# A change to a kernel

A Trainium2 kernel in raw Bass. Each change is traced through the code before it is run; then its result is given, and at the end why.

## The inputs

From the reference program:

~~~python
kernel_name = 'mk_gnn_ffn_d2_gnn_r32_da4e1a'
~~~

The reference program's inputs, by name, type and shape:

~~~text
x: float32 [96, 1024]
src: int32 [1632]
dst: int32 [1632]
edge_type_5: int32 [1632]
L0_gnn_edge_type_weights: float32 [4]
L0_gnn_wq: float32 [1024, 1024]
L0_gnn_bq: float32 [1024]
L0_gnn_wk: float32 [1024, 1024]
L0_gnn_bk: float32 [1024]
L0_gnn_wv: float32 [1024, 1024]
L0_gnn_bv: float32 [1024]
L0_gnn_wiq: float32 [1024, 1024]
L0_gnn_biq: float32 [1024]
L0_gnn_wik: float32 [1024, 1024]
L0_gnn_bik: float32 [1024]
L0_gnn_wiv: float32 [1024, 1024]
L0_gnn_biv: float32 [1024]
L0_gnn_wo: float32 [1024, 1024]
L0_gnn_bo: float32 [1024]
L0_ffn_W_exp: float32 [1024, 4096]
L0_ffn_b_exp: float32 [4096]
L0_ffn_up_weights: float32 [12, 2048, 2, 2]
L0_ffn_up_bias: float32 [4096]
L0_ffn_down_weights: float32 [12, 2048, 2, 2]
L0_ffn_W_con: float32 [4096, 1024]
L0_ffn_b_con: float32 [1024]
L0_ffn_down_bias: float32 [1024]
L1_gnn_rms_w: float32 [1024]
L1_gnn_W_down: float32 [1024, 256]
L1_gnn_Wl: float32 [256, 256]
L1_gnn_Wr: float32 [256, 256]
L1_gnn_att: float32 [4, 64]
L1_gnn_W_up: float32 [256, 1024]
L1_ffn_weight: float32 [1024, 1024]
L1_ffn_disha: float32 [64, 1024]
~~~

## The kernel

This version passes the check below. Parts that the changes do not touch are left out, as marked.

~~~python
from contextlib import ExitStack
import concourse.bass as bass
from concourse import mybir
F32 = mybir.dt.float32
F32R = mybir.dt.float32r
I32 = mybir.dt.int32
BF16 = mybir.dt.bfloat16
ALU = mybir.AluOpType
ACT = mybir.ActivationFunctionType
AX = mybir.AxisListType
P = 128
BANK = 512
T = 96
D = 1024
KD = D // P
HID = 4096
HEADS, HD = 16, 64
E = 1632
ET = (E + P - 1) // P
# ... lines 20 to 24 left out
SLOTS = 3
SLAB = 4096
STAGES = 6
GRP = 64
NT = HID // P
BIG = 1.0e30
LN_EPS, RMS_EPS = 1e-5, 1e-6
GNN = ["q", "k", "iq", "ik", "v", "iv", "o"]
# ... lines 33 to 39 stand in the diff
NSPLIT = 3
STREAM = GNN_SLABS + EXP_SLABS + CON_SLABS
def slot_of(slab):
    return slab % SLOTS if slab < STREAM else (2, 0)[slab - STREAM]
def split_parts(slab):
    if slab < GNN_SLABS:
        return (0, 0, 2, 1, 0, 0, 1, 1, 3, 3, 2, 1, 3, 3)[slab]
    return 3 if slab == STREAM else PARTS
def split_no(slab, part):
    return sum(split_parts(i) for i in range(slab)) + min(part, split_parts(slab) if slab < STREAM + 2 else 0)
# ... lines 50 to 55 left out
def program(nc, A, out):
    with ExitStack() as ctx:
        def sb(name, shape, dt=F32):
            return ctx.enter_context(nc.sbuf_tensor(name, shape, dt))
        def sem(name):
            return ctx.enter_context(nc.semaphore(name))
        ring = sb("ring", [P, SLOTS, SLAB])
# ... lines 63 to 65 left out
        bcs = sb("bcs", [T, D])
# ... lines 67 to 71 left out
        dst_hot = sb("dst_hot", [P, ET, T], F32R)
        loop_hot = sb("loop_hot", [T, T], F32R)
        src_live = sb("src_live", [P, ET, T])
# ... lines 75 to 77 left out
        code = sb("code", [P, ET])
        later = sb("later", [P, ET])
        live = sb("live", [P, ET])
        stands = sb("stands", [P, ET])
        live_code = sb("live_code", [P, ET])
# ... lines 83 to 106 left out
        e_lo = sb("e_lo", [P, LT, H1])
        pooled = sb("pooled", [P, T])
# ... lines 109 to 154 stand in the diff
            ("lr_lo", [T, 2 * G1], F32R),
            ("alpha", [T, 2 * H1, T], F32),
# ... lines 157 to 163 stand in the diff
        fmv, fm_hiv, fm_lov = ([f[:, i, :].rearrange("p (k t) -> p k t", t=T) for i in range(n)]
                               for f, n in ((fm, 3), (fm_hi, 2), (fm_lo, 2)))
        sfm = [small_fm[:, i, :].rearrange("p (k t) -> p k t", t=T) for i in range(3)]
# ... lines 167 to 173 stand in the diff
        down_in, up_in = sem("down_in"), sem("up_in")
# ... lines 175 to 186 stand in the diff
        xT_turned, xT_ready = sem("xT_turned"), sem("xT_ready")
# ... lines 188 to 194 stand in the diff
        shifted, exped = sem("shifted"), sem("exped")
        probs_ready = sem("probs_ready")
# ... lines 197 to 200 left out
        up1_done, up1_read = sem("up1_done"), sem("up1_read")
        up2_turned, up2_fm = sem("up2_turned"), sem("up2_fm")
        up2_done, up2_read0, up2_read1 = sem("up2_done"), sem("up2_read0"), sem("up2_read1")
        act_turned, act_biased, act_fm = sem("act_turned"), sem("act_biased"), sem("act_fm")
        dn1_done, dn1_read0, dn1_read1 = sem("dn1_done"), sem("dn1_read0"), sem("dn1_read1")
# ... lines 206 to 219 left out
        up_done = sem("up_done")
        fin_done, fin_ready = sem("fin_done"), sem("fin_ready")
# ... lines 222 to 231 stand in the diff
            return (ET - 1, 1, P, src_live[:, ET - 1:ET, :]), (ET, 1, T, ident[0:T, None, 0:T])
        def spread_low(engine, c, t0, n, w, hot):
            k = (t0 - 4 * c) * H1
            return engine.tensor_tensor(
# ... lines 236 to 241 stand in the diff
        @block.sync
# ... lines 243 to 280 stand in the diff
            sp.dma_start(ring[:, 0, 2048:3072].rearrange("p (k n) -> p k n", k=2)[:, :, G1:], A["w_r"]).then_inc(down_in, 16)
            sp.wait_ge(lo_ready, split_no(STREAM - SLOTS + 1, PARTS - 1) + 1)
            sp.dma_start(ring[:, 1, 0:2048], A["w_up"]).then_inc(up_in, 16)
            sp.dma_start(ring[0:64, 1, 2048:3072], A["disha"]).then_inc(up_in, 16)
            sp.dma_start(ring[64:128, 1, 2048:3072], A["disha"]).then_inc(up_in, 16)
            sp.wait_ge(lo_ready, split_no(STREAM - 1, PARTS - 1) + 1)
            sp.dma_start(ring[:, 2, :], A["stream"][STREAM]).then_inc(slab_in[2], 16)
            sp.wait_ge(lr_done, 1)
            sp.dma_start(ring[:, 0, :], A["stream"][STREAM + 1]).then_inc(slab_in[0], 16)
            for n in range(2):
                sp.wait_ge(fin_ready, n + 1)
                sp.dma_start(out[:, n * BANK:(n + 1) * BANK], xc[:, n * BANK:(n + 1) * BANK]).then_inc(out_done, 16)
# ... lines 293 to 310 stand in the diff
            nc.gpsimd.affine_select(out=ident[:], in_=ident[:], compare_op=ALU.not_equal, fill=1.0, base=0,
                                    pattern=[[-1, P]], channel_multiplier=1).then_inc(consts, 1)
            def root(n):
                pool.wait_ge(var_ready, n)
                nc.gpsimd.tensor_tensor(rstd[:], mv[:, 1:2], minus_half[:], ALU.pow).then_inc(rstd_ready, 1)
            root(1)
# ... lines 317 to 320 left out
            nc.gpsimd.memset(after[:], 1.0).then_inc(pool_step, 1)
            pool.wait_ge(pool_step, 3)
            nc.gpsimd.affine_select(out=after[:], in_=after[:], compare_op=ALU.is_gt, fill=0.0, base=0,
# ... lines 324 to 394 stand in the diff
            pool.wait_ge(rms_ready, 1)
            nc.gpsimd.tensor_tensor(rms[:], rms[:], rstd[:], ALU.mult).then_inc(rms_ready, 1)
            for c in range(3):
# ... lines 398 to 400 left out
                spread_low(nc.gpsimd, c, *groups(c)[0]).then_inc(rhs_lo_ready, 1)
            root(4)
        @block.scalar
        def _(act):
            act.dma_start(edge_cols[:], A["edge_cols"]).then_inc(edge_in, 16)
            act.dma_start(by_feature[:], A["by_feature"]).then_inc(small_in, 16)
            act.dma_start(etw[:], A["etw"].broadcast_to([T, 4])).then_inc(small_in, 16)
# ... lines 408 to 430 left out
            for j in range(6):
                for n in range(2):
# ... lines 433 to 441 left out
                    to, result = tok[:, j % 2, n * BANK:(n + 1) * BANK], bank[2 * (j % 2) + n][0:T, :]
                    if j in (0, 1, 4):
                        act.wait_ge(rstd_ready, 1)
                        nc.scalar.mul(to, result, rstd[:]).then_inc(tok_ready[j], 1)
                    else:
                        nc.scalar.copy(to, result).then_inc(tok_ready[j], 1)
# ... lines 448 to 454 left out
            def evac_up1(m):
                act.wait_ge(up1_done, m + 1)
                for h in range(2):
                    take_step(by_group, m, 6, h, nc.scalar.copy).then_inc(up1_read, 1)
            for n in range(EXP_SLABS):
# ... lines 460 to 463 left out
                act.wait_ge(part_used, PARTS * (GNN_SLABS + n + 1))
# ... lines 465 to 467 left out
                    act.wait_ge(rstd_ready, 2)
                nc.scalar.mul(tok[:, n % 2, 0:BANK], bank[n % 4][0:T, :], rstd[:]).then_inc(exp_tok, 1)
# ... lines 470 to 476 stand in the diff
            def gelu(c):
                act.wait_ge(act_biased, c + 1)
                g = B1[:, 4 * c:4 * c + 4, :]
                nc.scalar.activation(g, g, ACT.Gelu).then_inc(act_fm, 1)
            def evac_dn1(m):
                act.wait_ge(dn1_done, m + 1)
                take_step(by_group, m, STEP[m], 0, nc.scalar.copy).then_inc(dn1_read0, 1)
            for c in range(8):
                gelu(c)
                if c >= 6:
# ... lines 487 to 492 stand in the diff
                    split_until(GNN_SLABS + EXP_SLABS + c - 2, 3)
                act.wait_ge(dn2_done, c + 1)
                nc.scalar.copy(z_hi[:, 4 * c:4 * c + 4, :],
                               bank[(6, 2)[c % 2]][:, 0:4 * T].rearrange("p (r t) -> p r t", t=T)).then_inc(dn2_read0, 1)
                if c >= 1:
                    split_until(GNN_SLABS + EXP_SLABS + c - 1, 3 if c == 1 else 2)
# ... lines 499 to 501 left out
            nc.scalar.mul(lr_hi[:], bank[7][0:T, :], rms[:]).then_inc(lr_split, 1)
            act.wait_ge(lr_split, 2)
            nc.scalar.mul(tok[:, 1, 0:BANK], bank[7][0:T, :], rms[:]).then_inc(lr_ready, 1)
            for i in range(8):
# ... lines 506 to 510 left out
                nc.scalar.mul(small_fm[:, i % 2, 0:w], bank[i % 4][:, 0:w], 0.2).then_inc(z_scaled, 1)
            act.wait_ge(pair_shift, 1)
            nc.scalar.activation(alpha[:, 0:H1, :], alpha[:, 0:H1, :], ACT.Exp).then_inc(pair_exp, 1)
            split_until(STREAM + 2, 0)
        @block.tensor
        def _(pe):
            def part(i, c, lhs, dst, first, last):
# ... lines 518 to 525 left out
                for k in range(2):
# ... lines 527 to 531 left out
                    if split:
                        nc.tensor.matmul(b, lhs[1][:, tile, :], hi[:, cols], start=start, stop=False)
                        nc.tensor.matmul(b, lhs[1][:, tile, :], lo[:, cols], start=False, stop=False)
                        mm = nc.tensor.matmul(b, lhs[2][:, tile, :], hi[:, cols], start=False, stop=stop)
                    else:
                        mm = nc.tensor.matmul(b, lhs[0][:, tile, :], raw[:, cols], start=start, stop=stop)
# ... lines 538 to 541 left out
            def turn8(src, done, half_ready=None, before=0):
                for c in range(2):
                    if half_ready is not None:
                        pe.wait_ge(half_ready, before + c + 1)
                    for k in range(4):
                        mm = nc.tensor.transpose(bank[4 + c][:, k * T:(k + 1) * T],
# ... lines 548 to 552 left out
            def half(j, n, lhs, parts=range(PARTS)):
# ... lines 554 to 560 left out
            def probs_turn(g):
                pe.wait_ge(probs_ready, g + 1)
                for c in (2 * g, 2 * g + 1):
                    for i in range(4):
                        mm = nc.tensor.transpose(bank[4 + c][0:T, i * T:(i + 1) * T], S3[:, 4 * c + i, :],
# ... lines 566 to 570 left out
            for j in range(6):
# ... lines 572 to 588 left out
                half(j, 1, inputs[j], range(0, 2))
# ... lines 590 to 592 left out
                half(j, 1, inputs[j], range(2, 3))
                if j == 5:
# ... lines 595 to 602 stand in the diff
                    for t in range(ET):
                        mm = nc.tensor.matmul(bank[7][0:T, 0:T], dst_hot[:, t, :].bitcast(F32), src_hot[:, t, :],
                                              start=(t == 0), stop=(t == ET - 1))
                    mm.then_inc(counts_done, 1)
                if j == 4:
                    pe.wait_ge(fm_ready[3], 2)
                    pe.wait_ge(counts_read, 1)
                    for c in range(2):
                        if c == 1:
                            turn(4)
                        for par in range(2):
                            for i in range(4):
                                k = 4 * c + i
                                mm = nc.tensor.matmul(bank[SCORE[c][par]][0:T, i * T:(i + 1) * T],
                                                      fmv[2][64 * par:64 * par + 64, k, :],
                                                      fmv[0][64 * par:64 * par + 64, k, :], start=True, stop=True)
                            mm.then_inc(scores_done, 1)
            for c in range(2):
                pe.wait_ge(tok_ready[5], c + 1)
                pe.wait_ge(probsT_ready, 4)
                for k in range(4 * c, 4 * c + 4):
                    for par in range(2):
                        h = 2 * k + par
                        mm = nc.tensor.matmul(bank[2 + c][64 * par:64 * par + 64, (k - 4 * c) * T:(k - 4 * c + 1) * T],
                                              tok[:, 1, h * HD:(h + 1) * HD], PT[:, par * 8 + k, :],
                                              start=True, stop=True)
                mm.then_inc(attended, 1)
# ... lines 630 to 643 left out
            def exp_turn(n):
                pe.wait_ge(exp_tok, n + 1)
                if n >= 2:
                    pe.wait_ge(exp_fm, n - 1)
                for k in range(4):
# ... lines 649 to 658 stand in the diff
                if m == 0:
# ... lines 660 to 666 stand in the diff
                    exp_turn(n - 1)
                if n >= 3 and n % 2:
# ... lines 669 to 671 left out
            def turn4(c, src, b, done):
                for i in range(4 * c, 4 * c + 4):
                    mm = nc.tensor.transpose(b[:, (i - 4 * c) * T:(i - 4 * c + 1) * T], src[0:T, i * P:(i + 1) * P],
                                             ident[0:T, 0:T])
                mm.then_inc(done, 1)
            pe.wait_ge(up1_read, 8)
            pe.wait_ge(composed, 2)
            def up2(m):
                pe.wait_ge(up2_fm, max(2 * m + 2, 6 * (m % 2)))
# ... lines 681 to 687 stand in the diff
                if c >= 6:
                    pe.wait_ge(up2_fm, c - 5)
                turn4(c, U, bank[UPT[c]], up2_turned)
# ... lines 691 to 696 left out
            def dn1(m):
                pe.wait_ge(act_fm, 2 * m + 2)
                if STEP[m] == 2:
                    pe.wait_ge(act_biased, 6)
# ... lines 701 to 709 stand in the diff
                    pe.wait_ge(act_biased, c - 5)
                turn4(c, V, bank[UPT[c]], act_turned)
# ... lines 712 to 714 left out
                dn1(m)
            pe.wait_ge(dn1_read0, 4)
# ... lines 717 to 729 stand in the diff
                slab = GNN_SLABS + EXP_SLABS + s
                for parts in (range(0, 1), range(1, 2), range(2, 4)):
                    for k in range(2):
                        for c in parts:
                            n = split_no(slab, c)
                            pe.wait_ge(lo_ready, n + 1)
# ... lines 736 to 739 left out
                            mm = nc.tensor.matmul(b, z_lo[:, 4 * s + c, :], hi, start=False, stop=(c == 3))
                            if k == 1:
                                mm.then_inc(part_used, 1)
                            elif c == 3:
                                mm.then_inc(con_half, 1)
# ... lines 745 to 770 left out
            for m in range(2):
                for k in range(KD):
                    mm = nc.tensor.matmul(bank[6][:, m * T:(m + 1) * T], small[:, k * G1 + m * P:k * G1 + (m + 1) * P],
# ... lines 774 to 776 left out
            for k in range(2):
                mm = nc.tensor.matmul(bank[7][0:T, :], sfm[2][:, k, :], small[:, 2048 + k * 512:2048 + (k + 1) * 512],
# ... lines 779 to 782 left out
            def messages(c):
                w = min(BANK, EL - c * BANK)
                for f in range(2):
# ... lines 786 to 788 left out
                    for half, rows in enumerate((lr_hi, lr_lo)):
                        if half == 1 and i == 0:
                            pe.wait_ge(lr_split, 2)
                        for side, hot in enumerate((src_by_node, dst_by_node)):
                            mm = nc.tensor.matmul(bank[i % 4][:, 0:w], rows[:, side * G1 + f * P:side * G1 + (f + 1) * P],
# ... lines 794 to 796 left out
            def logits(c):
# ... lines 798 to 802 left out
                for t in range(4 * c, min(4 * c + 4, LT)):
                    w = P if t < ET else T
                    for f in range(2):
                        mm = nc.tensor.matmul(bank[(5, 7)[c % 2]][0:w, t * H1:(t + 1) * H1],
# ... lines 807 to 809 left out
            def spread(c):
# ... lines 811 to 813 left out
                for t in range(4 * c, min(4 * c + 4, LT)):
                    w, dst = (P, dst_hot[:, t, :]) if t < ET else (T, loop_hot[:])
# ... lines 816 to 869 left out
        def _(dve):
            steps = [0]
            def step(ins):
                steps[0] += 1
                ins.then_inc(dve_step, 1)
                dve.wait_ge(dve_step, steps[0])
# ... lines 876 to 899 left out
            def take_xT(t0, split, scale=None):
                for c in range(2):
                    dve.wait_ge(xT_turned, t0 + c + 1)
                    src = bank[4 + c][:, 0:4 * T].rearrange("p (k t) -> p k t", t=T)
# ... lines 904 to 911 left out
            def take_turn(j, dst, split=None):
                for c in range(2):
                    dve.wait_ge(turned[j], c + 1)
                    src = bank[4 + c][:, 0:4 * T].rearrange("p (k t) -> p k t", t=T)
                    ks = slice(4 * c, 4 * c + 4)
                    b = bias_fm[:, BIAS[j], ks, None].broadcast_to([P, 4, T])
                    ins = nc.vector.tensor_tensor(dst[:, ks, :], src, b, ALU.add)
# ... lines 919 to 942 left out
            nc.vector.tensor_tensor(dst_hot[:], dst_col[:, :, None].broadcast_to([P, ET, T]), nodes,
                                    ALU.is_equal).then_inc(hot_made, 1)
# ... lines 945 to 956 left out
            nc.vector.tensor_tensor(src_hot[:], src_col[:, :, None].broadcast_to([P, ET, T]), nodes,
                                    ALU.is_equal).then_inc(hot_made, 1)
            step(nc.vector.tensor_scalar(live[:], later[:], 0.0, None, ALU.is_equal))
            step(nc.vector.tensor_scalar(code[:], type_col, 0.0, 4.0, ALU.is_equal, ALU.mult))
# ... lines 961 to 968 stand in the diff
                                                op0=ALU.max, op1=ALU.add))
            step(nc.vector.tensor_copy(mtmp[:, 0, :], bank[6][0:T, 0:T]))
            step(nc.vector.tensor_scalar(mtmp[:, 1, :], mtmp[:, 0, :], 0.0, 4.0, ALU.is_equal, ALU.mult))
            step(nc.vector.tensor_tensor(mtmp[:, 1, :], mtmp[:, 1, :], ident[0:T, 0:T], ALU.mult))
            step(nc.vector.tensor_tensor(mtmp[:, 0, :], mtmp[:, 0, :], mtmp[:, 1, :], ALU.add))
# ... lines 974 to 979 left out
            nc.vector.tensor_scalar(absent[:], count[:], 0.0, -BIG, ALU.is_equal, ALU.mult).then_inc(counts_read, 1)
            sub_until(9, 1)
            dve.wait_ge(part_used, PARTS * 6)
            take_turn(3, fmv[0])
            sub_until(10, 2)
            def take_scores(c):
                for par in range(2):
                    dve.wait_ge(scores_done, 2 * c + par + 1)
                    at = (par * 8 + c * 4) * T
                    nc.vector.scalar_tensor_tensor(out=S[:, at:at + 4 * T].rearrange("p (h t) -> p h t", t=T),
# ... lines 990 to 992 left out
                                                   op0=ALU.mult, op1=ALU.add).then_inc(scores_read, 1)
# ... lines 994 to 1005 left out
            for g in range(2):
# ... lines 1007 to 1010 left out
                nc.vector.tensor_tensor(sl, sl, den[:, 8 * g:8 * g + 8, None].broadcast_to([T, 8, T]),
                                        ALU.mult).then_inc(probs_ready, 1)
# ... lines 1013 to 1026 left out
            dve.wait_ge(biased, 1)
            for n in range(2):
                cols = slice(n * BANK, (n + 1) * BANK)
                dve.wait_ge(part_used, PARTS * (13 + n))
                step(nc.vector.tensor_tensor(x[:, cols], x[:, cols], bank[n][0:T, :], ALU.add))
                st = nc.vector.bn_stats(stats[:, n, :], x[:, cols])
                if n == 0:
                    sub_until(14, 2)
            step(st)
# ... lines 1036 to 1068 stand in the diff
            evac_up2(3)
            def evac_dn1(m):
                dve.wait_ge(dn1_done, m + 1)
                take_step(by_group, m, STEP[m], 1, nc.vector.tensor_copy).then_inc(dn1_read1, 1)
            for c in range(8):
                dve.wait_ge(act_turned, c + 1)
                nc.vector.tensor_tensor(B1[:, 4 * c:4 * c + 4, :],
                                        bank[UPT[c]][:, 0:4 * T].rearrange("p (k t) -> p k t", t=T),
                                        upb[:, 4 * c:4 * c + 4, None].broadcast_to([P, 4, T]), ALU.add).then_inc(act_biased, 1)
# ... lines 1078 to 1082 left out
            def split_dn2(c):
                dve.wait_ge(dn2_read0, c + 1)
                nc.vector.tensor_tensor(z_lo[:, 4 * c:4 * c + 4, :],
                                        bank[(6, 2)[c % 2]][:, 0:4 * T].rearrange("p (r t) -> p r t", t=T),
                                        z_hi[:, 4 * c:4 * c + 4, :].bitcast(F32), ALU.subtract).then_inc(dn2_read1, 1)
            sub_until(CON, 2)
            for c in range(8):
                dve.wait_ge(dn2_turned, c + 1)
                if c == 0:
                    dve.wait_ge(dn1_done, 4)
# ... lines 1093 to 1102 left out
            split_dn2(7)
            sub_until(CON + 7, 0)
            sub_until(STREAM, 0)
# ... lines 1106 to 1111 stand in the diff
                step(nc.vector.tensor_tensor(x[:, cols], x[:, cols], bank[n][0:T, :], ALU.add))
                st = nc.vector.bn_stats(stats[:, n, :], x[:, cols])
            step(st)
            center()
            dve.wait_ge(centered, 6)
# ... lines 1117 to 1121 left out
            nc.vector.tensor_scalar(ms[:], ms[:], RMS_EPS, None, ALU.add).then_inc(ms_ready, 1)
# ... lines 1123 to 1143 left out
            def weigh(c):
                dve.wait_ge(e_done, c + 1)
                for t0, n, w, hot in groups(c):
                    logits = bank[(5, 7)[c % 2]][0:w, t0 * H1:(t0 + n) * H1]
                    high, low = (e[0:w, t0:t0 + n, :].rearrange("p t h -> p (t h)") for e in (e_hi, e_lo))
# ... lines 1149 to 1197 left out
            nc.vector.tensor_reduce(pooled[:], xT[:, :, :].rearrange("p k t -> p t k"), AX.X, ALU.add).then_inc(xT_ready, 1)
            sub_until(STREAM + 2, 0)
            for n in range(2):
# ... lines 1201 to 1204 left out
                nc.vector.scalar_tensor_tensor(out=xc[:, cols], in0=bank[2 + n][0:T, :], scalar=rstd[:],
                                               in1=x[:, cols], op0=ALU.mult, op1=ALU.add).then_inc(fin_ready, 1)
def lay_out(i):
# ... lines 1208 to 1217 left out
    con = a["L0_ffn_W_con"].reshape(GRP, NT, 2, D).transpose(2, 0, 1, 3).reshape(P, NT, D)
    slabs += [con[:, 4 * s:4 * s + 4].reshape(P, SLAB) for s in range(CON_SLABS)]
    slabs += halves(a["L1_ffn_weight"].T)
    def coefs(w):
# ... lines 1222 to 1231 stand in the diff
        return np.concatenate([v, np.full(EP - E, -1, v.dtype)])
    att = np.zeros((P, 2, H1), np.float32)
    for h in range(H1):
        att[64 * (h % 2):64 * (h % 2) + 64, h // 2, h] = a["L1_gnn_att"].reshape(H1, 64)[h]
# ... lines 1236 to 1254 left out
def kernel(**inputs):
# ... lines 1256 to 1259 left out
    A = {k: nc.dram_tensor(f"in_{k}", v.shape, mybir.dt.from_np(v.dtype), kind="ExternalInput").ap()
# ... lines 1261 to 1265 left out
~~~

## The check

Each version is built for the chip and then run in the instruction-level simulator with its race detector on. The run must end, and the outputs must be finite and agree with the reference within bounds. A version can fail by a data race, a semaphore race, a deadlock, NaN or inf, wrong values, a read of memory that it has not written, or a refusal by the build. The simulator fills memory that was never written with NaN and refuses most reads of bytes that still belong to an earlier tile. The race detector takes semaphore waits and drains, with what follows from them, as order. Queue order serves between TensorE's matmuls and transposes, except in the row-tile case below; on another engine it does not order a compute instruction's write after an earlier compute instruction's read, whatever the distance. It also counts as data races, when nothing orders them, two engines on one PSUM bank and 32-partition quadrant, reads included; two matmuls from different row tiles of one tiling mode into one bank and quadrant; and two Pool instructions in which different Q7 cores both read or both write the same 16 partitions, the cores being counted from each operand's start partition. A wait on an engine's compute instruction covers its earlier compute instructions. Most reads of SBUF or PSUM bytes last written under another tensor's name are refused, padding included.

## Change 1, to the kernel above

~~~diff
--- before.py
+++ after.py
@@ -33,7 +33,7 @@
 GNN_SLABS = 2 * len(GNN)
 EXP_SLABS = 8
 CON_SLABS = 8
-STAGED = 24
+EARLY = NT * (2 ** STAGES - 2)
 FEATS = 7 * KD + 2 * NT + 2 * H1
 PARTS = 4
 PART = SLAB // PARTS
@@ -109,46 +109,46 @@
         def phase(*tensors):
             with ExitStack() as space:
                 return [space.enter_context(nc.sbuf_tensor(name, shape, dt)) for name, shape, dt in tensors]
-        MIX = (("low{}", [P, NT, P], F32), ("high{}", [P, NT, P], F32))
-        def mixes(n):
-            return [(name.format(n), shape, dt) for name, shape, dt in MIX]
-        mix_low, mix_high, stage, ends, after, fm, fm_hi, fm_lo = phase(
-            *mixes(1),
-            ("stage", [P, HID], F32),
+        MIX = (("up_low{}", [P, NT, GRP]), ("early0{}", [P, EARLY]), ("early1{}", [P, EARLY]),
+               ("up_high{}", [P, NT, GRP]), ("dn_low{}", [P, NT, GRP]), ("dn_high{}", [P, NT, GRP]))
+        def mixes(n, skip=0):
+            return [(name.format(n), shape, F32) for name, shape in MIX[skip:]]
+        up_low, early0, early1, up_high, dn_low, dn_high, ends, after, fm, fm_hi, fm_lo = phase(
+            *mixes(""),
             ("ends", [P, 2, EP], F32),
             ("after", [P, EP], BF16),
             ("fm", [P, 3, KD * T], F32),
             ("fm_hi", [P, 2, KD * T], F32R),
             ("fm_lo", [P, 2, KD * T], F32R))
+        mix = (up_low, up_high, dn_low, dn_high)
+        early = (early0, early1)
         keys, dst_bc = ends[:, 0, :], ends[:, 1, :]
         junk = dst_bc.bitcast(BF16)[:, 0:EP]
-        _, _, _, src_hot, dst_code, S3 = phase(
+        *_, src_hot, dst_code, S3 = phase(
             *mixes("_1b"),
-            ("stage_1b", [P, HID], F32),
             ("src_hot", [P, ET, T], F32),
             ("dst_code", [P, ET, T], F32),
             ("scores", [T, HEADS, T], F32))
-        _, _, _, PT = phase(
+        *_, PT = phase(
             *mixes("_1c"),
-            ("stage_1c", [P, HID], F32),
             ("probs_by_source", [T, HEADS, T], F32))
-        _, _, V, B0, B1, U, cur_even, cur_odd = phase(
+        *_, B0, B1, U, bias2 = phase(
             *mixes("_2"),
-            ("V", [P, HID], F32),
             ("B0", [P, NT, T], F32),
             ("B1", [P, NT, T], F32),
             ("U", [P, HID], F32),
-            ("cur_even", [P, NT * 32], F32),
-            ("cur_odd", [P, NT * 16], F32))
-        by_node, _, z_lo, z_hi = phase(
-            ("by_node", [P, 2, NT * GRP], F32),
-            ("high_2b", [P, NT, P], F32),
+            ("bias2", [T, D], F32))
+        V, by_node = phase(
+            ("V", [P, HID], F32),
+            ("by_node", [P, 2, NT * GRP], F32))
+        z_lo, *_, z_hi = phase(
             ("z_lo", [P, HID], F32R),
+            ("between_2b", [P, 2 * EARLY + 4 * NT * GRP - HID], F32),
             ("z_hi", [P, NT, T], F32R))
         z_lo = z_lo[:, 0:NT * T].rearrange("p (n t) -> p n t", t=T)
-        _, hot_by_node, edge_rhs, edge_rhs_lo, lr_hi, lr_lo, alpha, small_fm, msg = phase(
+        hot_by_node, _, edge_rhs, edge_rhs_lo, lr_hi, lr_lo, alpha, small_fm, msg = phase(
+            ("hot_by_node", [P, 2, NT * GRP], F32R),
             ("by_node_3", [P, 2, NT * GRP], F32),
-            ("hot_by_node", [P, 2, NT * GRP], F32R),
             ("edge_rhs", [P, LT, H1, T], F32R),
             ("edge_rhs_lo", [P, 2, 4 * H1, T], F32R),
             ("lr_hi", [T, 2 * G1], F32R),
@@ -157,7 +157,6 @@
             ("small_fm", [P, 3, KD * T], F32),
             ("msg", [P, 2, EL], F32))
         bank = [ctx.enter_context(nc.psum_tensor(f"bank{i}", [P, BANK], F32)) for i in range(8)]
-        rows = mix_high[0:T, :, :].rearrange("p a n -> p (a n)")[:, 0:3 * D].rearrange("p (a n) -> p a n", a=3)
         by_group = U[:, :].rearrange("p (c g x) -> p g x c", g=NT, x=2)
         by_place = V[:, :].rearrange("p (g r x) -> p r x g", r=NT, x=2)
         S = S3[:, :, :].rearrange("p h t -> p (h t)")
@@ -167,7 +166,6 @@
         src_by_node = hot_by_node[0:T, 0, 0:EL]
         dst_by_node = hot_by_node[0:T, 1, 0:EL]
         x_in = sem("x_in")
-        rows_in = sem("rows_in")
         edge_in, ends_in = sem("edge_in"), sem("ends_in")
         small_in = sem("small_in")
         slab_in = [sem(f"slab_in{i}") for i in range(SLOTS)]
@@ -175,12 +173,13 @@
         hi_ready, lo_ready = sem("hi_ready"), sem("lo_ready")
         part_used = sem("part_used")
         coef_in = [sem(f"coef_in{i}") for i in range(4)]
+        bo_in, bias_in, con_biased = sem("bo_in"), sem("bias_in"), sem("con_biased")
+        dn_high_grown = sem("dn_high_grown")
         consts = sem("consts")
         loops_ready = sem("loops_ready")
-        hot_made, pool_hot = sem("hot_made"), sem("pool_hot")
-        composed, zeroed = sem("composed"), sem("zeroed")
-        running, upper_composed = sem("running"), sem("upper_composed")
-        biased, bcs_ready = sem("biased"), sem("bcs_ready")
+        hot_made = sem("hot_made")
+        composed = sem("composed")
+        biased = sem("biased")
         centered = sem("centered")
         var_ready, rstd_ready = sem("var_ready"), sem("rstd_ready")
         ms_ready, rms_ready = sem("ms_ready"), sem("rms_ready")
@@ -188,7 +187,6 @@
         tok_ready = [sem(f"tok_ready_{n}") for n in GNN]
         turned = [sem(f"turned_{n}") for n in GNN]
         fm_ready = [sem(f"fm_ready_{n}") for n in GNN]
-        live_ready = sem("live_ready")
         counts_done, counts_read = sem("counts_done"), sem("counts_read")
         soft_ready = sem("soft_ready")
         scores_done, scores_read = sem("scores_done"), sem("scores_read")
@@ -222,10 +220,9 @@
         out_done = sem("out_done")
         dve_step, act_step, pool_step = sem("dve_step"), sem("act_step"), sem("pool_step")
         block = ctx.enter_context(nc.Block())
-        def take_step(to, m, pair, j, copy):
-            first = 8 * m + 4 * j
-            return copy(to[0:T, first:first + 4, :, :],
-                        bank[pair + j][0:T, :].rearrange("p (n x c) -> p n x c", n=4, x=2))
+        def take_step(to, m, pair, x, copy):
+            return copy(to[0:T, 8 * m:8 * m + 8, x, :],
+                        bank[pair + x][0:T, :].rearrange("p (n c) -> p n c", n=8))
         def groups(c):
             if c < 3:
                 return ((4 * c, 4, P, src_live[:, 4 * c:4 * c + 4, :]),)
@@ -236,6 +233,14 @@
                 edge_rhs_lo[0:w, c % 2, k:k + n * H1, :].rearrange("p (n h) t -> p n h t", h=H1),
                 hot[:, :, None, :].broadcast_to([w, n, H1, T]),
                 e_lo[0:w, t0:t0 + n, :, None].broadcast_to([w, n, H1, T]), ALU.mult)
+        def grow(engine, k, s, groups=slice(0, NT)):
+            n = 2 ** s
+            before, at = NT * (n - 2), NT * (2 * n - 2)
+            cur = early[k % 2][:, before:before + NT * n].rearrange("p (g n) -> p g n", g=NT)
+            to = (early[k % 2][:, at:at + NT * 2 * n].rearrange("p (g n) -> p g n", g=NT)
+                  if s < STAGES - 1 else mix[k])[:, groups, :].rearrange("p g (b n) -> p g b n", b=2)
+            many = groups.stop - groups.start
+            return engine.tensor_tensor(to, cur[:, groups, None, :].broadcast_to([P, many, 2, n]), to, ALU.mult)
         SCORE = ((6, 7), (0, 1))
         STEP = (6, 2, 6, 2)
         UPT = (4, 5, 0, 1, 2, 3, 4, 5)
@@ -243,38 +248,33 @@
         def _(sp):
             def load(i):
                 sp.dma_start(ring[:, i % SLOTS, :], A["stream"][i]).then_inc(slab_in[i % SLOTS], 16)
-            def load_round(r):
-                for s in range(SLOTS):
-                    yield s
-                    sp.dma_start(ring[:, s, :],
-                                 A["stream"][bass.ds(r * SLOTS + s, 1)].rearrange("o p n -> (o p) n")
-                                 ).then_inc(slab_in[s], 16)
+            def coef(k):
+                sp.dma_start(early[k % 2][:], A["coef"][k, :, 0:EARLY]).then_inc(coef_in[k], 16)
+                sp.dma_start(mix[k][:, :, :].rearrange("p g n -> p (g n)"), A["coef"][k, :, EARLY:]).then_inc(coef_in[k], 16)
             sp.dma_start(x[:], A["x"]).then_inc(x_in, 16)
             for i in range(SLOTS):
                 load(i)
-            rounds = GNN_SLABS // SLOTS
-            with sp.Fori(1, rounds + 1) as r:
-                for s in load_round(r):
-                    sp.wait_ge(part_used, (r * SLOTS + s - SLOTS + 1) * PARTS)
-            for i in range((rounds + 1) * SLOTS, GNN_SLABS + SLOTS):
-                sp.wait_ge(part_used, (i - SLOTS + 1) * PARTS)
+            sp.dma_start(bcs[:], A["rows"][0:1, :].broadcast_to([T, D])).then_inc(bo_in, 16)
+            for i in range(SLOTS, STREAM):
+                if i - SLOTS < GNN_SLABS:
+                    sp.wait_ge(part_used, (i - SLOTS + 1) * PARTS)
+                else:
+                    sp.wait_ge(lo_ready, split_no(i - SLOTS, PARTS - 1) + 1)
                 load(i)
-            def split_round(r):
-                for s in load_round(r):
-                    sp.wait_ge(lo_ready, (r * SLOTS + s - SLOTS - GNN_SLABS + 1) * PARTS + split_no(GNN_SLABS, 0))
-            start = GNN_SLABS + SLOTS
-            for i in range(start, -(-start // SLOTS) * SLOTS):
-                sp.wait_ge(lo_ready, split_no(i - SLOTS, PARTS - 1) + 1)
-                load(i)
-            with sp.Fori(-(-start // SLOTS), STAGED // SLOTS) as r:
-                split_round(r)
-            sp.wait_ge(composed, 4)
-            load(STAGED)
-            for i in range(STAGED + 1, STAGED + SLOTS):
-                sp.wait_ge(lo_ready, split_no(i - SLOTS, PARTS - 1) + 1)
-                load(i)
-            with sp.Fori(STAGED // SLOTS + 1, STREAM // SLOTS) as r:
-                split_round(r)
+                if i == 5:
+                    coef(0)
+                if i == 8:
+                    coef(1)
+                if i == 10:
+                    sp.wait_ge(biased, 1)
+                    sp.dma_start(bcs[:], A["rows"][1:2, :].broadcast_to([T, D])).then_inc(bias_in, 16)
+                    sp.dma_start(bias2[:], A["rows"][2:3, :].broadcast_to([T, D])).then_inc(bias_in, 16)
+                if i == 20:
+                    sp.wait_ge(composed, 1)
+                    coef(2)
+                if i == 24:
+                    sp.wait_ge(composed, 2)
+                    coef(3)
             sp.wait_ge(lo_ready, split_no(STREAM - SLOTS, PARTS - 1) + 1)
             sp.dma_start(ring[:, 0, 0:2048], A["w_down"]).then_inc(down_in, 16)
             sp.dma_start(ring[:, 0, 2048:3072].rearrange("p (k n) -> p k n", k=2)[:, :, 0:G1], A["w_l"]).then_inc(down_in, 16)
@@ -293,18 +293,6 @@
             sp.wait_ge(out_done, 32)
         @block.gpsimd
         def _(pool):
-            stages = [stage] * 3 + [ring[:, STAGED % SLOTS, :]]
-            def coefs(k):
-                src = A["coef"][k]
-                stage = stages[k]
-                for s in range(STAGES):
-                    rows = 2 ** (STAGES + 1 - s)
-                    width = NT * 2 ** (s + 1)
-                    at = NT * (2 ** (s + 1) - 2)
-                    row_src = src[s].rearrange("(r f) -> r f", r=rows)
-                    pool.dma_start(stage[:, at:at + width],
-                                   row_src[:, None, :].broadcast_to([rows, 2 ** s, width])
-                                   ).then_inc(coef_in[k], 16)
             nc.gpsimd.memset(ident[:], 0.0).then_inc(pool_step, 1)
             nc.gpsimd.memset(minus_half[:], -0.5).then_inc(pool_step, 1)
             pool.wait_ge(pool_step, 2)
@@ -324,71 +312,21 @@
                                     pattern=[[1, EP]], channel_multiplier=-1).then_inc(consts, 1)
             pool.wait_ge(slab_in[2], 16)
             pool.dma_start(ends[:, :, :].bitcast(I32), A["ends"][None, :, :].broadcast_to([P, 2, EP])).then_inc(ends_in, 16)
-            pool.wait_ge(slab_in[7 % SLOTS], 16 * (7 // SLOTS + 1))
-            pool.dma_start(rows, A["rows"][None, :, :].broadcast_to([T, 3, D])).then_inc(rows_in, 16)
-            nc.gpsimd.memset(mix_low[:, :, :].rearrange("p n c -> p (n c)"), 0.0).then_inc(zeroed, 1)
-            pool.wait_ge(hot_made, 2)
-            pool.wait_ge(live_ready, 1)
-            nc.gpsimd.tensor_tensor(src_live[:], src_hot[:], stands[:, :, None].broadcast_to([P, ET, T]),
-                                    ALU.mult).then_inc(pool_hot, 1)
-            nc.gpsimd.tensor_tensor(dst_code[:], dst_hot[:].bitcast(F32), live_code[:, :, None].broadcast_to([P, ET, T]),
-                                    ALU.mult).then_inc(pool_hot, 1)
-            pool.wait_ge(rows_in, 16)
+            pool.wait_ge(bo_in, 16)
             pool.wait_ge(centered, 2)
-            nc.gpsimd.tensor_tensor(x[:], x[:], rows[:, 0, :], ALU.add).then_inc(biased, 1)
-            nc.gpsimd.tensor_tensor(bcs[:], rows[:, 1, :], rows[:, 2, :], ALU.add).then_inc(bcs_ready, 1)
-            pool.wait_ge(biased, 1)
-            pool.wait_ge(bcs_ready, 1)
-            nc.gpsimd.memset(mix_high[:, :, :].rearrange("p n c -> p (n c)"), 0.0).then_inc(zeroed, 1)
-            pool.wait_ge(slab_in[9 % SLOTS], 16 * (9 // SLOTS + 1))
-            coefs(0)
-            done = 3
-            for k in range(4):
-                mix = (mix_low, mix_high)[k % 2]
-                pool.wait_ge(coef_in[k], 16 * STAGES)
-                cur = stages[k][:, 0:NT * 2].rearrange("p (g n) -> p g n", g=NT)
-                for s in range(1, STAGES):
-                    n = 2 ** s
-                    at = NT * (2 * n - 2)
-                    coef = stages[k][:, at:at + NT * 2 * n].rearrange("p (g b n) -> p g b n", g=NT, b=2)
-                    if s < STAGES - 1:
-                        dst = (cur_even, cur_odd)[s % 2][:, 0:NT * 2 * n]
-                        new = dst.rearrange("p (g b n) -> p g b n", g=NT, b=2)
-                        ins = nc.gpsimd.tensor_tensor(new, cur[:, :, None, :].broadcast_to([P, NT, 2, n]), coef, ALU.mult)
-                        if k == 2 and s == STAGES - 2:
-                            ins.then_inc(running, 1)
-                            pool.wait_ge(running, 1)
-                        else:
-                            ins.then_inc(pool_step, 1)
-                            done += 1
-                            pool.wait_ge(pool_step, done)
-                        cur = dst.rearrange("p (g n) -> p g n", g=NT)
-                        continue
-                    if k < 2:
-                        pool.wait_ge(zeroed, k + 1)
-                    if k == 2:
-                        pool.wait_ge(lo_ready, split_no(STAGED - SLOTS, PARTS - 1) + 1)
-                        coefs(3)
-                        pool.wait_ge(up1_done, 4)
-                    if k == 3:
-                        pool.wait_ge(up2_done, 4)
-                    for h in range(1 if k == 2 else 2):
-                        hs = slice(64 * h, 64 * h + 64)
-                        new = mix[hs, :, 64 * h:64 * h + 64].rearrange("p g (b n) -> p g b n", b=2)
-                        ins = nc.gpsimd.tensor_tensor(new, cur[hs, :, None, :].broadcast_to([64, NT, 2, n]),
-                                                      coef[hs], ALU.mult)
-                        if h == 0 and k != 2:
-                            ins.then_inc(pool_step, 1)
-                            done += 1
-                            pool.wait_ge(pool_step, done)
-                    ins.then_inc(composed, 1)
-                    pool.wait_ge(composed, k + 1)
-                if k < 2:
-                    coefs(k + 1)
-                if k == 0:
-                    root(2)
-                if k == 2:
-                    pool.wait_ge(upper_composed, 1)
+            nc.gpsimd.tensor_tensor(x[:], x[:], bcs[:], ALU.add).then_inc(biased, 1)
+            root(2)
+            pool.wait_ge(coef_in[3], 32)
+            pool.wait_ge(lo_ready, split_no(GNN_SLABS + EXP_SLABS, 0))
+            for s in range(1, STAGES):
+                grow(nc.gpsimd, 3, s).then_inc(dn_high_grown, 1)
+                if s < STAGES - 1:
+                    pool.wait_ge(dn_high_grown, s)
+            pool.wait_ge(bias_in, 32)
+            pool.wait_ge(centered, 4)
+            nc.gpsimd.tensor_tensor(x[:], x[:], bcs[:], ALU.add).then_inc(pool_step, 1)
+            pool.wait_ge(pool_step, 4)
+            nc.gpsimd.tensor_tensor(x[:], x[:], bias2[:], ALU.add).then_inc(con_biased, 1)
             root(3)
             pool.wait_ge(ms_ready, 1)
             nc.gpsimd.tensor_tensor(rms[:], ms[:], minus_half[:], ALU.pow).then_inc(rms_ready, 1)
@@ -470,7 +408,7 @@
             evac_up1(2)
             evac_up1(3)
             act.wait_ge(composed, 3)
-            act.wait_ge(upper_composed, 1)
+            act.wait_ge(dn_high_grown, 1)
             for m in range(4):
                 act.wait_ge(up2_done, m + 1)
                 take_step(by_place, m, STEP[m], 0, nc.scalar.copy).then_inc(up2_read0, 1)
@@ -487,6 +425,7 @@
                     evac_dn1(c - 6)
             evac_dn1(2)
             evac_dn1(3)
+            act.wait_ge(dn_high_grown, STAGES - 1)
             act.dma_start(by_node[0:T, :, 0:EP].bitcast(I32), A["ends"][None, :, :].broadcast_to([T, 2, EP])).then_inc(idx_in, 16)
             for c in range(8):
                 if c >= 2:
@@ -595,8 +534,7 @@
                     probs_turn(1)
                 half(j, 1, inputs[j], range(3, PARTS))
                 if j == 3:
-                    pe.wait_ge(hot_made, 2)
-                    pe.wait_ge(pool_hot, 2)
+                    pe.wait_ge(hot_made, 3)
                     for t in range(ET):
                         nc.tensor.matmul(bank[6][0:T, 0:T], src_hot[:, t, :], dst_code[:, t, :],
                                          start=(t == 0), stop=(t == ET - 1))
@@ -649,10 +587,12 @@
                     mm = nc.tensor.transpose(bank[4 + n % 2][:, k * T:(k + 1) * T],
                                              tok[:, n % 2, k * P:(k + 1) * P], ident[0:T, 0:T])
                 mm.then_inc(exp_turned, 1)
-            def first_step(m, fm_in, mix, pair):
+            def first_step(m, fm_in, by, pair):
                 for g in range(8):
-                    mm = nc.tensor.matmul(bank[pair + g // 4][0:T, (g % 4) * P:(g % 4 + 1) * P],
-                                          fm_in[:, 8 * m + g, :], mix[:, 8 * m + g, :], start=True, stop=True)
+                    for x in range(2):
+                        half = slice(64 * x, 64 * x + 64)
+                        mm = nc.tensor.matmul(bank[pair + x][0:T, g * GRP:(g + 1) * GRP],
+                                              fm_in[half, 8 * m + g, :], by[half, 8 * m + g, :], start=True, stop=True)
                 return mm
             def up1(m):
                 pe.wait_ge(exp_fm, 2 * m + 2)
@@ -660,7 +600,7 @@
                     pe.wait_ge(composed, 1)
                 else:
                     pe.wait_ge(up1_read, 2 * m)
-                first_step(m, B1, mix_low, 6).then_inc(up1_done, 1)
+                first_step(m, B1, up_low, 6).then_inc(up1_done, 1)
             for n in range(EXP_SLABS):
                 expand(n)
                 if n >= 1:
@@ -681,7 +621,7 @@
                 if m >= 2:
                     pe.wait_ge(up2_read0, m - 1)
                     pe.wait_ge(up2_read1, m - 1)
-                first_step(m, B0, mix_high, STEP[m]).then_inc(up2_done, 1)
+                first_step(m, B0, up_high, STEP[m]).then_inc(up2_done, 1)
             for c in range(8):
                 if c < 2:
                     pe.wait_ge(exp_fm, 8)
@@ -701,9 +641,8 @@
                 if m >= 2:
                     pe.wait_ge(dn1_read0, m - 1)
                     pe.wait_ge(dn1_read1, m - 1)
-                first_step(m, B1, mix_low, STEP[m]).then_inc(dn1_done, 1)
+                first_step(m, B1, dn_low, STEP[m]).then_inc(dn1_done, 1)
             pe.wait_ge(composed, 3)
-            pe.wait_ge(upper_composed, 1)
             pe.wait_ge(up2_fm, 8)
             for c in range(8):
                 if c >= 6:
@@ -717,13 +656,15 @@
             pe.wait_ge(dn1_read1, 4)
             def dn2(c):
                 if c == 0:
-                    pe.wait_ge(composed, 4)
+                    pe.wait_ge(dn_high_grown, STAGES - 1)
                 pe.wait_ge(dn2_fm, c + 1)
                 if c >= 2:
                     pe.wait_ge(dn2_read1, c - 1)
                 for i in range(4):
-                    mm = nc.tensor.matmul(bank[(6, 2)[c % 2]][:, i * T:(i + 1) * T],
-                                          mix_high[:, 4 * c + i, :], B1[:, 4 * c + i, :], start=True, stop=True)
+                    for x in range(2):
+                        half = slice(64 * x, 64 * x + 64)
+                        mm = nc.tensor.matmul(bank[(6, 2)[c % 2]][half, i * T:(i + 1) * T],
+                                              dn_high[half, 4 * c + i, :], B1[half, 4 * c + i, :], start=True, stop=True)
                 mm.then_inc(dn2_done, 1)
             def contract_last(s):
                 pe.wait_ge(dn2_read1, s + 1)
@@ -961,8 +902,12 @@
             step(nc.vector.tensor_tensor(code[:], code[:], type_col, ALU.add))
             step(nc.vector.tensor_tensor(stands[:], src_col, dst_col, ALU.not_equal))
             step(nc.vector.tensor_tensor(stands[:], stands[:], live[:], ALU.mult))
-            nc.vector.tensor_tensor(live_code[:], live[:], code[:], ALU.mult).then_inc(live_ready, 1)
+            step(nc.vector.tensor_tensor(live_code[:], live[:], code[:], ALU.mult))
+            dve.wait_ge(hot_made, 2)
+            nc.vector.tensor_tensor(dst_code[:], dst_hot[:].bitcast(F32), live_code[:, :, None].broadcast_to([P, ET, T]),
+                                    ALU.mult).then_inc(hot_made, 1)
             sub_until(9, 0)
+            nc.vector.tensor_tensor(src_live[:], src_hot[:], stands[:, :, None].broadcast_to([P, ET, T]), ALU.mult)
             dve.wait_ge(counts_done, 1)
             dve.wait_ge(soft_ready, 1)
             step(nc.vector.scalar_tensor_tensor(out=sp_t[:, 3, :], in0=etw[:], scalar=0.0, in1=sp_t[:, 2, :],
@@ -1036,33 +981,42 @@
             center()
             take_xT(2, True)
             sub_until(15, 0)
-            dve.wait_ge(bcs_ready, 1)
-            step(nc.vector.tensor_tensor(x[:], x[:], bcs[:], ALU.add))
+            def compose(k, s, *groups):
+                if s == 1:
+                    dve.wait_ge(coef_in[k], 32)
+                ins = grow(nc.vector, k, s, *groups)
+                if s < STAGES - 1:
+                    step(ins)
+                elif groups[0].stop == NT:
+                    ins.then_inc(composed, 1)
             for n in range(EXP_SLABS):
                 sub_until(GNN_SLABS + min(n + 2, EXP_SLABS), 2)
                 dve.wait_ge(exp_turned, n + 1)
                 nc.vector.tensor_tensor(B1[:, 4 * n:4 * n + 4, :],
                                         bank[4 + n % 2][:, 0:4 * T].rearrange("p (k t) -> p k t", t=T),
                                         bexp[:, 4 * n:4 * n + 4, None].broadcast_to([P, 4, T]), ALU.add).then_inc(exp_fm, 1)
+                k = n // 4
+                if n % 4 == 0:
+                    for s in (1, 2, 3):
+                        compose(k, s)
+                elif n % 4 == 1:
+                    compose(k, 4)
+                    compose(k, 5, slice(0, NT // 4))
+                elif n % 4 == 2:
+                    compose(k, 5, slice(NT // 4, NT))
+                elif n == 7:
+                    for s in (1, 2, 3, 4):
+                        compose(2, s)
+            compose(2, 5, slice(0, NT))
+            dve.wait_ge(composed, 3)
+            dve.wait_ge(dn_high_grown, 1)
             def evac_up2(m):
                 dve.wait_ge(up2_done, m + 1)
                 take_step(by_place, m, STEP[m], 1, nc.vector.tensor_copy).then_inc(up2_read1, 1)
-            dve.wait_ge(running, 1)
-            dve.wait_ge(up1_done, 4)
-            n = GRP // 2
-            at = NT * (2 * n - 2)
-            nc.vector.tensor_tensor(
-                mix_low[64:128, :, 64:128].rearrange("p g (b n) -> p g b n", b=2),
-                cur_even[64:128, :].rearrange("p (g n) -> p g n", g=NT)[:, :, None, :].broadcast_to([64, NT, 2, n]),
-                stage[64:128, at:at + NT * 2 * n].rearrange("p (g b n) -> p g b n", g=NT, b=2), ALU.mult
-            ).then_inc(upper_composed, 1)
             for c in range(8):
                 dve.wait_ge(up2_turned, c + 1)
                 nc.vector.tensor_copy(B0[:, 4 * c:4 * c + 4, :],
                                       bank[UPT[c]][:, 0:4 * T].rearrange("p (k t) -> p k t", t=T)).then_inc(up2_fm, 1)
-                if c == 6:
-                    dve.wait_ge(composed, 3)
-                    dve.wait_ge(upper_composed, 1)
                 if c >= 6:
                     evac_up2(c - 6)
             evac_up2(2)
@@ -1106,6 +1060,7 @@
             for n in range(2):
                 cols = slice(n * BANK, (n + 1) * BANK)
                 if n == 0:
+                    dve.wait_ge(con_biased, 1)
                     dve.wait_ge(con_half, 1)
                 else:
                     dve.wait_ge(part_used, PARTS * STREAM)
@@ -1222,10 +1177,11 @@
         low, high = [], []
         for s in range(STAGES):
             v = w[s].reshape(NT, 2, 2 ** (5 - s), 2 ** s, 2, 2)
-            low.append(v.transpose(1, 2, 5, 0, 4, 3).reshape(-1))
+            low.append(v.transpose(1, 2, 5, 0, 4, 3))
             v = w[s + 6].reshape(2 ** (5 - s), 2 ** s, NT, 2, 2, 2)
-            high.append(v.transpose(3, 0, 5, 2, 4, 1).reshape(-1))
-        return [np.stack(low), np.stack(high)]
+            high.append(v.transpose(3, 0, 5, 2, 4, 1))
+        return [np.concatenate([np.repeat(v.reshape(2 ** (STAGES + 1 - s), -1), 2 ** s, axis=0)
+                                for s, v in enumerate(half)], axis=1) for half in (low, high)]
     def by_feature(v, k):
         return v.reshape(k, P).T
     def edge_list(v):
~~~

### Trace

Step 1. The hunks in order.
- Constants: `STAGED` goes, `EARLY = NT * (2 ** STAGES - 2)` = 1984.
- Overlays: four separate 64-column mixes, `early0/1`, `bias2`; `V`, `by_node`, `z_lo` and `hot_by_node` move.
- Semaphores: `rows_in`, `pool_hot`, `zeroed`, `running`, `upper_composed`, `bcs_ready`, `live_ready` go; `bo_in`, `bias_in`, `con_biased`, `dn_high_grown` arrive.
- `take_step` splits by x; `grow` is new.
- SP: static loads, coefficient and bias DMAs.
- Pool: grows mix 3 only, adds the biases.
- ACT: new waits on `dn_high_grown`.
- PE: half-height matmuls in `first_step` and `dn2`.
- DVE: `dst_code`, `src_live`, `compose`, a `con_biased` wait.
- Host: coefficients pre-repeated.

Step 2. Does the host layout match? For stage s, `v.reshape(2 ** (STAGES + 1 - s), -1)` repeated 2^s times gives 128 rows of NT·2^(s+1). Widths 64+128+256+512+1024 = 1984, then 2048. `A["coef"][k, :, 0:EARLY]` and the rest fit `early` [P,1984] and a mix of 2048. Row p//2^s is what the former broadcast DMA placed at partition p. The stacking line is left out.

Step 3. `grow` indices. s=1: n=2, before=0, cur is 64 words, target starts at 64 for 128 words. s=3: before=192, target 448..960. s=5: n=32, before=960, cur 960..1984, target `mix[k]` viewed as 2×32. The in-place operand is elementwise at equal addresses. Each DVE stage below 5 passes through `step`, and Pool waits `dn_high_grown, s`. The grow chains are ordered.

Step 4. The matmuls. The old mix was block diagonal over 64 rows. Now x=0 reads partitions 0:64 and writes `bank[pair]`; x=1 reads 64:128 and writes `bank[pair + 1]`, columns g·64. `take_step` copies [T,8,64] to groups 8m..8m+7, half x, so values land where the old ones did. Do two row tiles meet in one bank? x fixes the bank. In `dn2` both halves use one bank, but output partitions 0:64 and 64:128 are separate quadrants. The Trainium skill's PSUM page treats different quadrants as independent. Bank 6 held a `dn1` result from row tile 0 on partitions 0:96; `dn2` x=1 touches 64:96 only after `dn1_read0, 4` and `dn1_read1, 4`. Start partitions 0 and 64 match the operands. In `up2` and `dn1` ACT still reads bank pair, DVE pair+1, and in `up1` ACT still reads both, so no bank changes its reader.

Step 5. Bytes. `up_low` 0..8192, `early0` ..16128, `early1` ..24064, `up_high` ..32256, `dn_low` ..40448, `dn_high` ..48640. `V` covers 0..16384, so it takes the first 256 bytes of `early1`, exactly the 64 words that stage 1 of mix 3 reads. ACT and DVE wait `composed, 3` and `dn_high_grown, 1` before writing `V`; `up2_done` covers the `up1` reads of `up_low`. Pool stages 2 to 5 read `early1` from word 64 on, beyond `V`.

Step 6. `by_node` is at 16384..32768 and would reach 512 bytes into `dn_low`, but the DMA writes 0:EP, with EP=1664: 16384..23040 and 24576..31232. ACT waits `dn_high_grown, STAGES - 1` = 5 first, and `evac_dn1(3)` puts the `up_high` readers behind it. `by_node_3` sits at the same offset.

Step 7. `z_lo` is at 0..16384 over `V`, whose turns precede `dn2`. `between_2b` is 3968+8192−4096 = 8064 words, so `z_hi` starts at 48640 with `B0`, as it must. `hot_by_node` now lies over `z_lo`, whose readers are the contraction matmuls. The line writing it is left out; in the printed lines nothing writes it before the contraction, so no finding rests there. `edge_rhs` crosses `dn_high` at 40448, and it already lay over the old `z_lo`.

Step 8. `bias2`: 48640+12288+12288+16384 = 89600. Phase one ends at 48640+13312+3328+9216+6144+6144 = 86784, so the early DMA at i=10 disturbs nothing. Later `msg` may overlap it, but the x sum after the contraction waits `con_biased` before anything that leads to messages. The phase-two peak stays small against the final phase.

Step 9. SP progress. At i=10 it waits `biased, 1`, needing `bo_in` (issued before the loop) and `centered, 2` from the first centring. At i=20 it waits `composed, 1`, made in DVE trip n=2 after `sub_until(18, 2)`, which needs slab 18 at most. At i=24, `load(24)` needs slab 21's split, present at n=6 by `sub_until(22, 2)`; slab 22 needs only slab 19. `composed, 2` follows in that trip. `coef(3)` then frees Pool, whose `lo_ready, split_no(22, 0)` is already reachable. DVE at n=7 needs `coef_in[2]` = 32, issued at i=20. PE `up1(0)` at n=3 comes after `exp_turn(2)`, so DVE's n=2 trip can finish. No cycle shows.

Step 10. Reuse by DMA. `coef(2)` overwrites `early0` after `composed, 1`; `coef(3)` overwrites `early1` after `composed, 2`. The partial stage-5 calls with stops 8 increment nothing; the later call with stop 32 increments and covers them. Both DMAs of a pair are awaited as 32.

Step 11. DVE masks. `live_code` and `stands` are stepped, `hot_made, 2` covers both hot tensors, `dst_code` makes it 3, and PE waits 3. `src_live` has no increment: do its readers have order? The following stepped instructions on DVE cover it, and Pool reads it after `rms_ready`, behind later DVE increments. `PT` overwriting `src_hot` depends on probabilities that DVE issues and signals later.

Step 12. Biases. `bcs` is reloaded only after `biased`. Pool waits `bias_in, 32` and `centered, 4`; `dve.wait_ge(centered, 6)` after the third centring fits two increments each. The printed `pool_step` total was 3 (the old `done = 3`), so the wait for 4 is the new add alone. The second add then signals `con_biased`, which DVE awaits before touching x. All Pool operands start at partition 0, so no two Q7 cores mix.

Step 13. Weighing. No fault follows from the printed lines. The riskiest new access is the `V` write over the first 256 bytes of `early1`, closed by `act.wait_ge(dn_high_grown, 1)` and its DVE twin. The remaining doubt is the hidden write of `hot_by_node` over `z_lo`. The forecast is a pass.

Verdict before the run: it passes the check (chance of passing: 82 in 100).

### Result

The version passed the check. It also gave the right result on a Trainium2 chip.

## Why change 1 passed

A near version failed with a data race:

~~~text
RaceCondition: Single-core race (core 0)
READ(bias2) without proper synchronization with prior op WRITE(U) which is Activation instruction #89, but this READ is only synchronized with Activation instructions through #87.
Prior Instruction I-405 : ACT TensorCopy wait:S[up1_done]>=3 out=[dt.float32@U_set+32:[[4096, 96], [2, 8], [64, 64]]] in=[dt.float32@bank6_set:[[512, 96], [1, 512]]]  update:S[up1_read]++1
Current Instruction I-178 :  PL TensorTensor wait:S[pool_step]>=4 out=[dt.float32@x_set:[[1024, 96], [1, 1024]]] in=[dt.float32@x_set:[[1024, 96], [1, 1024]], dt.float32@bias2_set:[[1024, 96], [1, 1024]]] op=AluOpType.add  update:S[con_biased]++1
~~~

From that version to this one:

~~~diff
--- before.py
+++ after.py
@@ -114,5 +114,5 @@
         def mixes(n, skip=0):
             return [(name.format(n), shape, F32) for name, shape in MIX[skip:]]
-        up_low, early0, early1, up_high, dn_low, dn_high, ends, after, fm, fm_hi, fm_lo, bias2 = phase(
+        up_low, early0, early1, up_high, dn_low, dn_high, ends, after, fm, fm_hi, fm_lo = phase(
             *mixes(""),
             ("ends", [P, 2, EP], F32),
@@ -120,6 +120,5 @@
             ("fm", [P, 3, KD * T], F32),
             ("fm_hi", [P, 2, KD * T], F32R),
-            ("fm_lo", [P, 2, KD * T], F32R),
-            ("bias2", [T, D], F32))
+            ("fm_lo", [P, 2, KD * T], F32R))
         mix = (up_low, up_high, dn_low, dn_high)
         early = (early0, early1)
@@ -134,9 +133,10 @@
             *mixes("_1c"),
             ("probs_by_source", [T, HEADS, T], F32))
-        *_, B0, B1, U = phase(
+        *_, B0, B1, U, bias2 = phase(
             *mixes("_2"),
             ("B0", [P, NT, T], F32),
             ("B1", [P, NT, T], F32),
-            ("U", [P, HID], F32))
+            ("U", [P, HID], F32),
+            ("bias2", [T, D], F32))
         V, by_node = phase(
             ("V", [P, HID], F32),
~~~

The likeliest break was where `bias2` sits. SP loads it in the stream loop at `i == 10`. Pool reads it in the add that increments `con_biased`, after `bias_in, 32`, `centered, 4` and `pool_step, 4`. These waits do not order it against all of ACT's copies into `U`: the message puts the copy #89 outside them.

Here the line `("bias2", [T, D], F32))` stands after `U` in the same `phase`. `U` covers bytes 73216 to 89600 and `bias2` 89600 to 93696, so they share nothing. Phase one ends at 86784, so the early load also hits no live tensor of that phase.

The near version put `bias2` last in phase one, at 86784 to 90880. `U`, at 73216 to 89600, covered 2816 of those bytes. I-405 writes `U` from word 32 with step 64 in c, which passes word 3392, where the shared bytes begin. The message says I-178 is synchronised with ACT only through #87, while that write is #89. The order was missing, and `bias2` could be overwritten before Pool added it.

The deciding rule comes from the check and the message: overlapping bytes on two engines, at least one of which writes them, need order through semaphore waits or drains, with what follows from them. This version removes the overlap and adds no wait. It passed, and gave the right result on the chip.

The trace in hindsight. Step 8 decided it, but only partly: it sums `bias2` to 89600 with `U`'s 16384 bytes inside, and ends phase one at 86784. It tests the early load against phase one and never asks about ACT's writes to `U`. Step 13 names `V` over `early1` as riskiest, a real overlap closed by its quoted wait, yet not the one the near run broke on. Recounted, one remark is false: step 8 ends by calling the phase-two peak small against the final phase. That peak is 93696 bytes, the end of `bias2`, while the final phase, with `LT` 14, `H1` 4 and `G1` 256 inferred from the printed shapes, ends at 99328 at most. Nothing in the forecast rests on that remark. Steps 2 and 7 rested on left-out lines (the stacking line, the write of `hot_by_node`), and step 12 took two increments per `centered` stage from the printed wait values. Step 8 left `msg` to ordering in part. The pass settles these doubts for this version.

To carry over. When a tensor is loaded early and read late in hand-overlaid SBUF, compute its byte range against the tensors of every overlay that is written between the load and the last read, not only the phase in which it is loaded.
